# A change to a kernel

A Trainium2 kernel in raw Bass. Each change is traced through the code before it is run; then its result is given, and at the end why.

## The kernel

This version passes the check below. Parts that the changes do not touch are left out, as marked.

~~~python
from contextlib import ExitStack
import numpy as np
import concourse.bass as bass
from concourse import mybir
F32 = mybir.dt.float32
F32R = mybir.dt.float32r
BF16 = mybir.dt.bfloat16
I32 = mybir.dt.int32
U32 = mybir.dt.uint32
ALU = mybir.AluOpType
ACT = mybir.ActivationFunctionType
AX = mybir.AxisListType.X
P = 128
BATCH, SEQ, D = 4, 1024, 256
DT = D // P
T = SEQ // P
NT = BATCH * T
HEADS, DH = 16, 16
# ... lines 19 to 21 left out
EXPERTS, FF = 4, 1024
SLOTS = NT + EXPERTS - 1
# ... lines 24 to 27 left out
IN_PROJ = 2 * INNER + 2 * STATE + MHEADS
# ... lines 29 to 43 left out
    def __init__(self, eng, sem, base=0):
        self.eng, self.sem, self.base, self.n = eng, sem, base, 0
    def __call__(self, ins, wait=True):
# ... lines 47 to 53 left out
    step(nc.vector.memset(var_eps, 0.0), wait=False)
# ... lines 55 to 59 left out
def attention(nc, X, C, A):
    HALF = T // 2
# ... lines 62 to 128 left out
    BANK = {e: i % BANKS for i, e in enumerate(entries)}
    BY_DVE = [e for e in entries if e[0] in ("lora", "out")]
    BY_ACT = [e for e in entries if e[0] in ("xt", "qk", "v", "max")]
    PIECES = [e for e in entries if e[0] != "chunk"]
# ... lines 133 to 140 left out
    with ExitStack() as held, ExitStack() as ctx:
        sems = Semaphores(nc, held)
        def sb(name, shape, dt=F32):
            return ctx.enter_context(nc.sbuf_tensor("a_" + name, shape, dt))
        def sem(name):
            return sems("a_" + name)
        ps_e = ctx.enter_context(nc.psum_tensor("a_ps_e", [P, 2, 2, 512], F32))
        ps_m = ctx.enter_context(nc.psum_tensor("a_ps_m", [P, BANKS, 512], F32))
# ... lines 149 to 167 left out
        mean_var = sb("mean_var", [P, NT, 2])
        var_eps = sb("var_eps", [P, NT])
        rstd = sb("rstd", [P, NT])
        xn = sb("xn", [P, HALF, D])
# ... lines 172 to 182 left out
        stats = C["stats"]
        scr = [nc.dram_tensor(f"a_scr_{n}", (2, HEADS // 2, 4, DH, SEQ), F32, kind="Internal").ap() for n in "qk"]
        sums_d = nc.dram_tensor("a_sums", (2, 2, 2, GROUP, 512), F32, kind="Internal").ap()
        w_in, x_in, tables_in = sem("w_in"), [sem(f"x_in{b}") for b in range(BATCH)], sem("tables_in")
        dve_step, pool_step, wt_ps, wt_sb, scr_ready, scr_filled = (
            sem(n) for n in ("dve_step", "pool_step", "wt_ps", "wt_sb", "scr_ready", "scr_filled"))
        var_ready, rstd_ready, picked_ready, selected, ones_ready = (
            sem(n) for n in ("var_ready", "rstd_ready", "picked_ready", "selected", "ones_ready"))
        xn_ready, piece_ps, piece_act, piece_dve = (
            sem(n) for n in ("xn_ready", "piece_ps", "piece_act", "piece_dve"))
# ... lines 193 to 204 left out
        def rows(r):
# ... lines 206 to 208 left out
        def _(sp):
# ... lines 210 to 234 left out
            def keep(blk, i):
                sp.wait_ge(low_ready, 4 * blk + i + 1)
                n, half = i % 2, i // 2
                to = scr[n][blk % 2, :, :, :, half * 512:(half + 1) * 512]
# ... lines 239 to 251 left out
            def divide(U, c):
                B = U // 2
# ... lines 254 to 288 left out
        def _(dve):
# ... lines 290 to 302 left out
            def moments(b):
                for t in range(b * T, (b + 1) * T):
                    step(nc.vector.bn_stats(stats[:, t], X[:, t]), wait=t + 1 == (b + 1) * T)
                for t in range(b * T, (b + 1) * T):
                    step(nc.vector.bn_aggr(mean_var[:, t], stats[:, t]), wait=t + 1 == (b + 1) * T)
                nc.vector.tensor_scalar(var_eps[:, b * T:(b + 1) * T], mean_var[:, b * T:(b + 1) * T, 1], LN_EPS, None,
                                        ALU.add).then_inc(var_ready, 1)
            def norm(b, t):
                if t == 0:
                    dve.wait_ge(rstd_ready, b + 1)
                if t == 0 and b >= 1:
                    dve.wait_ge(piece_ps, PIECE_NO["xt", b - 1, 3] + 1)
                if t == HALF:
                    dve.wait_ge(piece_ps, PIECE_NO["xt", b, 1] + 1)
                nc.vector.tensor_scalar(xn[:, t % HALF], X[:, b * T + t], mean_var[:, b * T + t, 0:1],
                                        rstd[:, b * T + t:b * T + t + 1], ALU.subtract, ALU.mult).then_inc(xn_ready, 1)
# ... lines 319 to 325 left out
            def add_out(b, i):
                e = "out", b, i
                dve.wait_ge(piece_ps, PIECE_NO[e] + 1)
                to = X[:, b * T + 2 * i:b * T + 2 * i + 2]
                nc.vector.tensor_tensor(to, to, ps_m[:, BANK[e]].rearrange("p (t d) -> p t d", t=2), ALU.add
                                        ).then_inc(piece_dve, 1)
            def maxima(k0, k1):
                for k in range(k0, k1):
                    p, (i, c, r) = k // NC, CHUNKS[k % NC]
                    bank, w = BANK["chunk", k], width(k)
# ... lines 336 to 394 left out
        def _(pool):
# ... lines 396 to 446 left out
            def scale(B, c):
# ... lines 448 to 510 left out
        def _(act):
            def evacuate(e):
                act.wait_ge(piece_ps, PIECE_NO[e] + 1)
                what, k, i = e[0], e[1], e[-1]
                bank = ps_m[:, BANK[e]]
                if what == "xt":
                    if k >= 1 and i == 0:
                        act.wait_ge(piece_ps, max(PIECE_NO["qk", 2 * k - 1, 3], PIECE_NO["v", k - 1, 3]) + 1)
                    nc.scalar.copy(x_t[:, i % 2, i // 2 * 512:i // 2 * 512 + 512], bank).then_inc(piece_act, 1)
                elif what == "qk":
                    if k >= 1:
                        act.wait_ge(low_ready, 4 * (k - 1) + i + 1)
                    nc.scalar.copy(raw[:, i], bank).then_inc(piece_act, 1)
                elif what == "v":
# ... lines 525 to 528 left out
                    to = vals[:, k % 2, 2 * i:2 * i + 2].rearrange("p t (h c) -> p t h c", c=17)[:, :, 0:HEADS, 0:DH]
                    nc.scalar.copy(to, bank.rearrange("p (t h d) -> p t h d", t=2, h=HEADS)).then_inc(piece_act, 1)
                else:
                    if k >= 2:
                        act.wait_ge(rows_in[(k - 2) % BUFS], 32 * ((k - 2) // BUFS + 1))
                    nc.scalar.copy(less_t[:, k % 2], bank[0:2 * T, 0:P]).then_inc(piece_act, 1)
            def round_high(blk, i):
# ... lines 536 to 540 left out
                nc.scalar.copy(high[:, i % 2].bitcast(F32R), raw[:, i]).then_inc(high_ready, 1)
            def take_sums(U, c):
# ... lines 543 to 546 left out
                nc.scalar.copy(acc[:, c], ps_a[:]).then_inc(acc_sb, 1)
# ... lines 548 to 555 left out
            for m in range(4):
                act.wait_ge(wt_ps, m + 1)
                nc.scalar.copy(w_t[:, m], ps_e[:, m // 2, m % 2, :].rearrange("p (t d) -> p t d", t=DT)).then_inc(wt_sb, 1)
            for m in range(4):
                act.wait_ge(wt_ps, 5 + m)
                nc.scalar.copy(b_t[:, m], ps_e[0:64, m // 2, m % 2, 0:D]).then_inc(wt_sb, 1)
# ... lines 562 to 593 left out
        def _(pe):
            ident = C["ident"]
            pe.wait_ge(w_in, 16 * 12)
# ... lines 597 to 618 left out
            def low_rank(b, m):
                bank = bank_of(("lora", b, m))
# ... lines 621 to 627 left out
            def turn_x(b, i):
                bank = bank_of(("xt", b, i))
                d, half = i % 2, i // 2
                pe.wait_ge(xn_ready, b * T + half * HALF + HALF)
# ... lines 632 to 634 left out
            def project(blk, i):
                bank = bank_of(("qk", blk, i))
# ... lines 637 to 643 left out
            def values(b, i):
                bank = bank_of(("v", b, i))
# ... lines 646 to 652 left out
            def project_out(b, i):
                bank = bank_of(("out", b, i))
# ... lines 655 to 662 left out
            def turn_less(p):
                bank = bank_of(("max", p))
                pe.wait_ge(less_ready, p + 1)
                nc.tensor.transpose(bank[0:2 * T, 0:P], less[:, p % 2], ident).then_inc(piece_ps, 1)
# ... lines 667 to 679 left out
            def scores(k):
                p, (i, c, r) = k // NC, CHUNKS[k % NC]
                bank = bank_of(("chunk", k))
                if k % NC == 0:
                    pe.wait_ge(pair_in[p % BUFS], 32 * (p // BUFS + 1))
                w = width(k)
                nc.tensor.matmul(bank[:, 0:w], q_st[rows(r), p % BUFS, i * P:(i + 1) * P],
                                 k_st[rows(r), p % BUFS, 512 * c:512 * c + w], start=True, stop=True).then_inc(score_ps, 1)
            def shifted(U, n):
# ... lines 689 to 737 left out
def routed_ffn(nc, X, C, F, name):
    FT = FF // P
    HALVES = 2
    PER = NT // HALVES
    XE = 4
    MARKS = 3
    with ExitStack() as held, ExitStack() as ctx:
        sems = Semaphores(nc, held)
        def sb(n, shape, dt=F32):
            return ctx.enter_context(nc.sbuf_tensor(name + n, shape, dt))
        def sem(n):
            return sems(name + n)
        ps_g = ctx.enter_context(nc.psum_tensor(name + "ps_g", [P, 2, 512], F32))
        ps_u = ctx.enter_context(nc.psum_tensor(name + "ps_u", [P, 2, 512], F32))
        ps_h = ctx.enter_context(nc.psum_tensor(name + "ps_h", [P, 2, 512], F32))
        ps_x = ctx.enter_context(nc.psum_tensor(name + "ps_x", [P, 512], F32))
        ps_y = ctx.enter_context(nc.psum_tensor(name + "ps_y", [P, 512], F32))
        w_gu = sb("w_gu", [P, EXPERTS, DT, 2, FF])
        w_hi = sb("w_hi", [P, EXPERTS, DT, 2 * FF], F32R)
        w_d = sb("w_d", [P, EXPERTS, FT, D])
        w_r = sb("w_r", [P, DT, 32])
        lanes = sb("lanes", [P, 1 + P])
        b_r = sb("b_r", [P, EXPERTS])
        mean_var = sb("mean_var", [P, NT, 2])
# ... lines 762 to 767 stand in the diff
        hot = sb("hot", [P, NT, EXPERTS])
        taken = sb("taken", [P, NT])
        hot_b = sb("hot_b", [P, NT, EXPERTS], BF16)
        before_b = sb("before_b", [P, P], BF16)
        ones_b = sb("ones_b", [P, P], BF16)
        ones = sb("ones", [P, NT])
        upto = sb("upto", [P, NT, EXPERTS])
        place = sb("place", [P, NT, EXPERTS])
# ... lines 776 to 780 left out
        part_w = sb("part_w", [P, 3, NT])
        part_b = sb("part_b", [P, 3, NT], BF16)
        owner = sb("owner", [P, 2, SLOTS])
        owner_i = sb("owner_i", [P, SLOTS], I32)
        marks = sb("marks", [P, 2, MARKS, SLOTS])
        token = sb("token", [P, SLOTS])
        token_i = sb("token_i", [P, SLOTS], U32)
        scale = sb("scale", [P, SLOTS])
        xe_stats = sb("xe_stats", [P, 2, 6])
        xe_mv = sb("xe_mv", [P, 2, 2])
        xe_ve = sb("xe_ve", [P, 2])
# ... lines 792 to 819 stand in the diff
            sem(n) for n in ("spread", "rs_ready", "xe_normed", "xe_ps", "xe_sb", "xe_split"))
        gate_ps, gate_sb, up_ps, hid_ready, ht_ps, ht_lo, ht_hi, y_ps, row_sb = (
            sem(n) for n in ("gate_ps", "gate_sb", "up_ps", "hid_ready", "ht_ps", "ht_lo", "ht_hi", "y_ps", "row_sb"))
        def fetches(k, n):
            return 16 * (F["turn"] * len(range(k, SLOTS, XE)) + len(range(k, n, XE)))
        def sends(k, n):
# ... lines 826 to 833 stand in the diff
        block = ctx.enter_context(nc.Block())
        @block.sync
        def _(sp):
            sp.wait_ge(cleared, 1)
# ... lines 838 to 849 stand in the diff
            if F["turn"] == 0:
                for k in range(2):
                    sp.wait_ge(sent[k], sends(k, SLOTS))
                back = y_rows.rearrange("(t p) d -> p t d", p=P)
                for b in range(BATCH):
                    sp.dma_start(X[:, b * T:(b + 1) * T], back[:, b * T:(b + 1) * T]).then_inc(returned[b], 16)
        @block.vector
# ... lines 857 to 862 stand in the diff
            def moments(b):
                for t in range(b * T, (b + 1) * T):
                    step(nc.vector.bn_stats(C["stats"][:, t], X[:, t]), wait=t + 1 == (b + 1) * T)
                for t in range(b * T, (b + 1) * T):
# ... lines 867 to 899 stand in the diff
            step(nc.vector.tensor_scalar(hot[:], logits[:], 0.0, None, ALU.is_equal))
            step(nc.vector.tensor_copy(taken[:], hot[:, :, 0]))
            for e in range(1, EXPERTS):
# ... lines 903 to 911 stand in the diff
                step(nc.vector.tensor_tensor_scan(upto[:, :, e], ones[:], totals[:, :, e], 0.0, ALU.mult, ALU.add),
                     wait=e + 1 == EXPERTS)
            step(nc.vector.tensor_tensor(place[:], upto[:], totals, ALU.subtract))
            step(nc.vector.tensor_tensor(place[:], place[:], ps_g[:, 0, 0:P].rearrange("p (t e) -> p t e", e=EXPERTS),
                                         ALU.add))
            step(nc.vector.tensor_tensor(over[:], upto[:, NT - 1, :].unsqueeze(2).to_broadcast([P, EXPERTS, NT]),
                                         C["tile_tokens"].unsqueeze(1).to_broadcast([P, EXPERTS, NT]), ALU.is_gt))
            step(nc.vector.tensor_reduce(tiles[:], over[:], AX, ALU.add))
# ... lines 920 to 932 left out
            dve.wait_ge(saved, 16 * BATCH)
            wide = [P, NT, SLOTS]
            step(nc.vector.tensor_tensor(at_slot[:, :, 0], slot[:].unsqueeze(2).to_broadcast(wide),
                                         C["slot_no"].unsqueeze(1).to_broadcast(wide), ALU.is_equal))
            step(nc.vector.tensor_tensor(at_slot[:, :, 1], at_slot[:, :, 0],
                                         C["tile_tokens"].unsqueeze(2).to_broadcast(wide), ALU.mult), wait=False)
            nc.vector.tensor_scalar(at_slot[:, :, 2], at_slot[:, :, 0], lanes[:, 0:1], None, ALU.mult).then_inc(slot_ready, 1)
            for q in range(4):
                some = slice(q * T, (q + 1) * T)
# ... lines 942 to 945 left out
            for e in range(2, EXPERTS):
                step(nc.vector.tensor_scalar(owner[:, 1, :], C["slot_no"], first[:, e:e + 1], None, ALU.is_ge))
                step(nc.vector.tensor_tensor(owner[:, 0, :], owner[:, 0, :], owner[:, 1, :], ALU.add))
            nc.vector.tensor_copy(owner_i[:], owner[:, 0, :]).then_inc(owner_ready, 1)
            dve.wait_ge(token_ps, 1)
            step(nc.vector.tensor_copy(marks[:, 0], ps_g[:, 0, 0:MARKS * SLOTS].rearrange("p (m s) -> p m s", m=MARKS)))
            step(nc.vector.tensor_scalar(token[:], marks[:, 0, 0], -float(NT * P), float(NT * P), ALU.mult, ALU.add))
# ... lines 953 to 969 stand in the diff
                step(nc.vector.bn_aggr(xe_mv[:, j % 2], xe_stats[:, j % 2]))
                nc.vector.tensor_scalar(xe_ve[:, j % 2:j % 2 + 1], xe_mv[:, j % 2, 1:2], LN_EPS, None, ALU.add
                                        ).then_inc(spread, 1)
            def center(j):
                dve.wait_ge(rs_ready, j + 1)
                if j >= 2:
                    dve.wait_ge(xe_ps, j - 1)
                nc.vector.tensor_scalar(xe_n[:, j % 2], xe[:, j % XE], xe_mv[:, j % 2, 0:1], xe_rs[:, j % 2:j % 2 + 1],
                                        ALU.subtract, ALU.mult).then_inc(xe_normed, 1)
            def take(j):
                dve.wait_ge(xe_ps, j + 1)
                nc.vector.tensor_copy(xe_hi[:], ps_x[:, 0:D]).then_inc(xe_sb, 1)
# ... lines 982 to 984 left out
            def combine(j):
                dve.wait_ge(up_ps, j + 1)
                dve.wait_ge(gate_sb, j + 1)
                nc.vector.tensor_tensor(hid, gate, ps_u[:].rearrange("p b f -> p (b f)"), ALU.mult
                                        ).then_inc(hid_ready, 1)
            def hidden(j):
                dve.wait_ge(ht_ps, j + 1)
                nc.vector.tensor_copy(hid_t[:, 0:512], ps_h[:, 0]).then_inc(ht_lo, 1)
            def result(j):
                dve.wait_ge(y_ps, j + 1)
                if j >= 2:
# ... lines 996 to 1014 stand in the diff
                if j >= 1:
                    result(j - 1)
                if j + 2 < SLOTS:
                    center(j + 2)
            result(SLOTS - 1)
            if F["turn"] == 0:
                for b in range(BATCH):
                    dve.wait_ge(returned[b], 16)
                    for t in range(b * T, (b + 1) * T):
                        last = nc.vector.bn_stats(C["stats"][:, t], X[:, t])
# ... lines 1025 to 1035 stand in the diff
                nc.gpsimd.indirect_dma_start(
                    out=xe[:, j % XE], out_offset=None, in_=x_rows,
                    in_offset=bass.IndirectOffsetOnAxis(ap=token_i[:, j:j + 1], axis=0),
                    bounds_check=NT * P - 1, oob_is_err=False).then_inc(fetched[j % XE], 16)
            def send(j):
                pool.wait_ge(row_sb, j + 1)
                nc.gpsimd.indirect_dma_start(
                    out=y_rows, out_offset=bass.IndirectOffsetOnAxis(ap=token_i[:, j:j + 1], axis=0),
                    in_=rows[:, j % 2], in_offset=None, bounds_check=NT * P - 1, oob_is_err=False
                    ).then_inc(sent[j % 2], 16)
            def root(j):
                pool.wait_ge(spread, j + 1)
                if j >= 2:
                    pool.wait_ge(xe_normed, j - 1)
                inverse_root(nc, xe_rs[:, j % 2:j % 2 + 1], xe_ve[:, j % 2:j % 2 + 1], C).then_inc(rs_ready, 1)
# ... lines 1051 to 1064 stand in the diff
                if j + 2 < SLOTS:
                    root(j + 2)
                if j >= 1:
                    send(j - 1)
                if j + 3 < SLOTS:
                    fetch(j + 3)
            send(SLOTS - 1)
            for k in range(2):
# ... lines 1073 to 1097 stand in the diff
                if j >= 1:
                    act.wait_ge(hid_ready, j)
                nc.scalar.activation(gate, ps_g[:].rearrange("p b f -> p (b f)"), ACT.Silu).then_inc(gate_sb, 1)
            def hidden(j):
                act.wait_ge(ht_ps, j + 1)
                nc.scalar.copy(hid_t[:, 512:1024], ps_h[:, 1]).then_inc(ht_hi, 1)
            for j in range(SLOTS):
                activate(j)
                hidden(j)
        @block.tensor
# ... lines 1108 to 1125 stand in the diff
                                                stop=(d == DT - 1), tile_position=(0, 32 * u))
# ... lines 1127 to 1143 stand in the diff
            pe.wait_ge(hot_ready, 1)
# ... lines 1145 to 1166 stand in the diff
                    pe.wait_ge(xe_split, j)
                for d in range(DT):
                    last = nc.tensor.transpose(ps_x[:, d * P:(d + 1) * P], xe_n[:, j % 2, d * P:(d + 1) * P], ident)
                last.then_inc(xe_ps, 1)
# ... lines 1171 to 1177 stand in the diff
                        high = w_hi[:, bass.ds(e, 1), :, col:col + 512]
                        low = w_gu[:, bass.ds(e, 1), :, k, c * 512:(c + 1) * 512].bitcast(F32R)
                        terms = [(xe_hi, high), (xe_hi, low), (xe_lo, high)]
                        for n, (x, w) in enumerate(terms):
                            if x is xe_lo and col == 0:
                                pe.wait_ge(xe_split, j + 1)
                            for d in range(DT):
                                last = nc.tensor.matmul(ps[:, c], x[:, d * P:(d + 1) * P],
                                                        w[:, :, d].rearrange("p a f -> p (a f)"),
                                                        start=(n == d == 0), stop=(n == len(terms) - 1 and d == DT - 1))
                    last.then_inc(done, 1)
            def down(j, e):
                pe.wait_ge(ht_lo, j + 1)
# ... lines 1191 to 1196 stand in the diff
                    last = nc.tensor.matmul(ps_y[:, 0:D], hid_t[:, f * P:(f + 1) * P],
                                            w_d[:, bass.ds(e, 1), f].rearrange("p a d -> p (a d)"), start=(f == 0),
                                            stop=(f == FT - 1))
                last.then_inc(y_ps, 1)
            def turn_hidden(j):
                pe.wait_ge(hid_ready, j + 1)
                for f in range(FT):
                    last = nc.tensor.transpose(ps_h[:, f // 4, (f % 4) * P:(f % 4 + 1) * P], hid[:, f * P:(f + 1) * P],
                                               ident)
                last.then_inc(ht_ps, 1)
            def expert_of(j):
                return pe.value_load(owner_i[0:1, j:j + 1], min_val=0, max_val=EXPERTS - 1)
# ... lines 1209 to 1214 stand in the diff
                    turn(j + 1)
                turn_hidden(j)
            down(SLOTS - 1, expert_of(SLOTS - 1))
        ctx.close()
        sems.clear(name)
def mamba(nc, X, C, M):
    ZT = INNER // P
    with ExitStack() as ctx:
        def sb(n, shape, dt=F32):
            return ctx.enter_context(nc.sbuf_tensor("m_" + n, shape, dt))
        def sem(n):
            return C["sems"]("m_" + n)
        def ps(n, banks=1):
            return ctx.enter_context(nc.psum_tensor("m_ps_" + n, [P, banks, 512], F32))
        ps_r, ps_t, ps_b, ps_y, ps_o, ps_s, ps_z = ps("r", 2), ps("t"), ps("b"), ps("y"), ps("o"), ps("s"), ps("z")
        w_in = sb("w_in", [P, DT, IN_PROJ])
# ... lines 1231 to 1240 left out
        mean_var = sb("mean_var", [P, NT, 2])
        var_eps = sb("var_eps", [P, NT])
        rstd = sb("rstd", [P, NT])
        xn = sb("xn", [P, 2, D])
        xn_t = sb("xn_t", [P, DT, SEQ])
# ... lines 1246 to 1270 left out
        loaded, fixed, step_done, act_fixed, stats_ready, rstd_ready, stats_step = (
            sem(n) for n in ("loaded", "fixed", "step_done", "act_fixed", "stats_ready", "rstd_ready", "stats_step"))
        xn_ready, xn_added, xt_ps, xt_sb, conv_ps, pre_ready, conv_ready, xbc_ready = (
            sem(n) for n in ("xn_ready", "xn_added", "xt_ps", "xt_sb", "conv_ps", "pre_ready", "conv_ready", "xbc_ready"))
        z_ps, z_ready, dt_ps, dt_step, dt_exp, dta_ready, sums_ps, sums_ready, exps_ready = (
            sem(n) for n in ("z_ps", "z_ready", "dt_ps", "dt_step", "dt_exp", "dta_ready", "sums_ps", "sums_ready",
                             "exps_ready"))
        turned_ps, gram_ps, decay_ps, b_ready, decay_ready, mix_ready, xdt_ready, xds_ready = (
            sem(n) for n in ("turned_ps", "gram_ps", "decay_ps", "b_ready", "decay_ready", "mix_ready", "xdt_ready",
                             "xds_ready"))
        diag_ps, off_ps, state_ps, state_ready, y_sum, gate_step, y_ready, sq_ready, mean_ready, rms_ready = (
            sem(n) for n in ("diag_ps", "off_ps", "state_ps", "state_ready", "y_sum", "gate_step", "y_ready",
                             "sq_ready", "mean_ready", "rms_ready"))
        yt_ps, yt_sb, out_ps, x_added, off_used = (sem(n) for n in ("yt_ps", "yt_sb", "out_ps", "x_added", "off_used"))
# ... lines 1285 to 1288 left out
        def _(sp):
            sp.dma_start(w_in[:], M["w_in"].rearrange("(t p) e -> p t e", p=P)).then_inc(loaded, 16)
            sp.dma_start(w_out[:], M["w_out"].rearrange("(t p) d -> p t d", p=P)).then_inc(loaded, 16)
            with nc.allow_non_contiguous_dma(reason="a few hundred words of parameters"):
                sp.dma_start(norm_w[:], M["norm_w"].rearrange("(t p) -> p t", p=P)).then_inc(loaded, 16)
                sp.dma_start(conv_b[:], M["conv_b"].rearrange("(t p) -> p t", p=P)).then_inc(loaded, 16)
                sp.dma_start(conv_w[:], M["conv_w"].rearrange("(t p) k -> p t k", p=P)).then_inc(loaded, 16)
            sp.dma_start(dt_bias[:], spread(M["dt_bias"])).then_inc(loaded, 16)
            sp.dma_start(a_neg[:, 0], spread(M["A_log"])).then_inc(loaded, 16)
            sp.dma_start(skip[:], spread(M["D"])).then_inc(loaded, 16)
            sp.wait_ge(loaded, 16 * 8)
# ... lines 1300 to 1308 left out
        def _(dve):
            row_stats(nc, Steps(dve, stats_step), [], C["stats"], mean_var, var_eps[:], stats_ready)
            dve.wait_ge(loaded, 16 * 8)
            step = Steps(dve, fixed)
            step(nc.vector.tensor_copy(ident_b[:], C["ident"]))
# ... lines 1314 to 1321 left out
            dve.wait_ge(rstd_ready, 1)
            NSTEP = CT * (TAPS - 2) + 7 + 2 + T
            with dve.Fori(0, BATCH) as b:
                step = Steps(dve, step_done, b * NSTEP)
                for t in range(T):
                    if t >= 2:
                        dve.wait_ge(xt_ps, b * T + t - 1)
                        dve.wait_ge(xn_added, b * T + t - 1)
                    nc.vector.tensor_scalar(xn[:, t % 2], x_tile(b, t), mean_var[:, bass.ds(b * T + t, 1), 0],
                                            rstd[:, bass.ds(b * T + t, 1)], ALU.subtract, ALU.mult
                                            ).then_inc(xn_ready, 1)
# ... lines 1333 to 1342 left out
                def flat(w):
# ... lines 1344 to 1347 left out
                nc.vector.scalar_tensor_tensor(flat(e), flat(v), -1.0, flat(v), ALU.mult, ALU.max).then_inc(dt_step, 1)
                dve.wait_ge(dt_exp, b * 2 + 1)
                nc.vector.tensor_scalar(u, e, 1.0, None, ALU.add).then_inc(dt_step, 1)
# ... lines 1351 to 1361 left out
                dve.wait_ge(sums_ps, b + 1)
# ... lines 1363 to 1365 left out
                nc.vector.tensor_tensor(acs[:, 1], two[:, 1], acs[:, 0], ALU.subtract).then_inc(sums_ready, 1)
# ... lines 1367 to 1369 left out
                def front(t):
                    N = b * T + t
                    dve.wait_ge(turned_ps, N + 1)
# ... lines 1373 to 1384 left out
                def middle(t):
# ... lines 1386 to 1394 left out
                    nc.vector.tensor_tensor(state[:], state[:], by_head(ps_s[:, 0]), ALU.add).then_inc(state_ready, 1)
                    dve.wait_ge(off_used, N + 1)
                    dve.wait_ge(diag_ps, N + 1)
                    nc.vector.tensor_tensor(y[:, t % 2], y[:, t % 2], by_head(ps_y[:, 0]), ALU.add).then_inc(y_sum, 1)
# ... lines 1399 to 1403 left out
                def last(t):
# ... lines 1405 to 1408 left out
                    nc.vector.scalar_tensor_tensor(x_tile(b, t), ps_z[:, 0, 0:D], rms[:], x_tile(b, t), ALU.mult,
                                                   ALU.add).then_inc(x_added, 1)
# ... lines 1411 to 1426 left out
        def _(pool):
            pool.wait_ge(stats_ready, 1)
            inverse_root(nc, rstd[:], var_eps[:], C).then_inc(rstd_ready, 1)
            with pool.Fori(0, BATCH) as b:
                for t in range(T):
                    pool.wait_ge(xn_ready, b * T + t + 1)
                    nc.gpsimd.tensor_tensor(x_tile(b, t), x_tile(b, t), xn[:, t % 2], ALU.add).then_inc(xn_added, 1)
                def weigh(t):
# ... lines 1435 to 1437 left out
                    nc.gpsimd.tensor_tensor(xds[:], xdt[:], heads(e_rest[:, t]), ALU.mult).then_inc(xds_ready, 1)
# ... lines 1439 to 1447 left out
                for t in range(T):
# ... lines 1449 to 1453 left out
                    nc.gpsimd.tensor_tensor(y[:, t % 2], y[:, t % 2], xskip[:, t % 2], ALU.add).then_inc(gate_step, 1)
                    pool.wait_ge(gate_step, N + 1)
                    nc.gpsimd.tensor_tensor(y[:, t % 2], y[:, t % 2], by_head(z_act[:, t]), ALU.mult).then_inc(y_ready, 1)
# ... lines 1457 to 1460 left out
        def _(act):
# ... lines 1462 to 1464 left out
            with act.Fori(0, BATCH) as b:
# ... lines 1466 to 1474 left out
                def channels(n):
                    c = ORDER[n]
                    for k, bank in enumerate((ps_y, ps_o)):
# ... lines 1478 to 1482 left out
                        nc.scalar.activation(conv[:, n % 2, 512 * k:512 * (k + 1)], bank[:, 0], ACT.Identity,
                                             scale=conv_w[:, c, 3:4], bias=conv_b[:, c:c + 1]).then_inc(pre_ready, 1)
# ... lines 1485 to 1530 left out
                def turned(t):
                    N = b * T + t
                    act.wait_ge(yt_ps, N + 1)
                    if t >= 1:
                        act.wait_ge(out_ps, N)
                    nc.scalar.copy(y_t[:], ps_y[:, 0]).then_inc(yt_sb, 1)
# ... lines 1537 to 1549 left out
        def _(pe):
            ident = C["ident"]
            pe.wait_ge(loaded, 16 * 8)
            pe.wait_ge(fixed, 4 + ZT + 1)
            with pe.Fori(0, BATCH) as b:
# ... lines 1555 to 1569 left out
                for n, c in enumerate(ORDER):
# ... lines 1571 to 1585 left out
                    if n == 0:
                        pe.wait_ge(dta_ready, b + 1)
                        flat = dta[:].rearrange("p t h -> p (t h)")
# ... lines 1589 to 1691 left out
def program(nc, I, out, phases):
    with ExitStack() as ctx:
        X = ctx.enter_context(nc.sbuf_tensor("x_res", [P, NT, D], F32))
        table = ctx.enter_context(nc.sbuf_tensor("table", [P, CONSTS], F32))
        C = {
# ... lines 1697 to 1705 left out
        C["stats"] = ctx.enter_context(nc.sbuf_tensor("row_statistics", [P, NT, 6], F32))
        C["sems"] = Semaphores(nc, ctx)
        C["begun"] = begun = ctx.enter_context(nc.semaphore("begun"))
# ... lines 1709 to 1720 left out
def phase_ffn(which):
    def phase(nc, X, C, I, out):
        F = {k: I["L0_ffn_" + k] for k in ("Wr", "br", "Wg", "Wu", "Wd")}
        F["lanes"] = I["const_lanes"]
        F["x_rows"] = nc.dram_tensor(which + "x_rows", (NT * P, D), F32, kind="Internal").ap()
        F["turn"] = ("g1_", "g2_").index(which)
        F["y_rows"] = (nc.dram_tensor(which + "y_rows", (NT * P, D), F32, kind="Internal").ap() if F["turn"] == 0
# ... lines 1728 to 1734 left out
def kernel(**inputs):
# ... lines 1736 to 1739 left out
    I = {k: nc.dram_tensor(k, a.shape, mybir.dt.from_np(a.dtype), kind="ExternalInput").ap()
# ... lines 1741 to 1744 left out
~~~

## The check

Each version is built for the chip and then run in the instruction-level simulator with its race detector on. The run must end, and the outputs must be finite and agree with the reference within bounds. A version can fail by a data race, a semaphore race, a deadlock, NaN or inf, wrong values, a read of memory that it has not written, or a refusal by the build. The simulator fills memory that was never written with NaN and refuses most reads of bytes that still belong to an earlier tile. The race detector takes semaphore waits and drains, with what follows from them, as order. Queue order serves between TensorE's matmuls and transposes, except in the row-tile case below; on another engine it does not order a compute instruction's write after an earlier compute instruction's read, whatever the distance. It also counts as data races, when nothing orders them, two engines on one PSUM bank and 32-partition quadrant, reads included; two matmuls from different row tiles of one tiling mode into one bank and quadrant; and two Pool instructions in which different Q7 cores both read or both write the same 16 partitions, the cores being counted from each operand's start partition. A wait on an engine's compute instruction covers its earlier compute instructions. Most reads of SBUF or PSUM bytes last written under another tensor's name are refused, padding included.

## Change 1, to the kernel above

~~~diff
--- before.py
+++ after.py
@@ -762,6 +762,8 @@
         var_eps = sb("var_eps", [P, NT])
         rstd = sb("rstd", [P, NT])
         logits = sb("logits", [P, NT, EXPERTS])
+        w_sums = sb("w_sums", [P, EXPERTS])
+        shift = sb("shift", [P, NT, EXPERTS])
         best = sb("best", [P, NT])
         expd = sb("expd", [P, NT, EXPERTS])
         top_w = sb("top_w", [P, NT])
@@ -792,28 +794,30 @@
         xe_rs = sb("xe_rs", [P, 2])
         later = w_d[:].rearrange("p e f d -> p (e f d)")
         xn_t = later[:, 0:4096].rearrange("p (a g q) -> p a g q", a=DT, g=4)
-        xn = later[:, 4096:5120].rearrange("p (a d) -> p a d", a=4)
-        logits_t = later[:, 5120:5632]
+        logits_t = later[:, 4096:4608]
+        ones_f = later[:, 4608:4608 + P]
         flat = X[:].rearrange("p t d -> p (t d)")
         at_row = flat[:, 0:2048].bitcast(BF16).rearrange("p (t c) -> p t c", c=P)
-        at_slot = flat[:, 2048:2048 + NT * MARKS * SLOTS].bitcast(BF16).rearrange(
-            "p (t m s) -> p t m s", t=NT, m=2 * MARKS)
-        gate, hid, hid_t = (flat[:, FF * k:FF * (k + 1)] for k in range(3))
-        free = 2048 + NT * MARKS * SLOTS
+        free = 2048 + NT * (MARKS + 1) * SLOTS // 2
+        at_slot = flat[:, 2048:free].bitcast(BF16).rearrange("p (t m s) -> p t m s", t=NT, m=MARKS + 1)
+        hid_t = flat[:, 0:FF]
+        rows = flat[:, FF:FF + 2 * D].rearrange("p (a d) -> p a d", a=2)
         xe = flat[:, free:free + XE * D].rearrange("p (a d) -> p a d", a=XE)
         xe_n = flat[:, free + XE * D:free + (XE + 2) * D].rearrange("p (a d) -> p a d", a=2)
-        rows = flat[:, free + (XE + 2) * D:free + (XE + 4) * D].rearrange("p (a d) -> p a d", a=2)
+        gate, hid = (flat[:, free + (XE + 2) * D + FF * k:free + (XE + 2) * D + FF * (k + 1)] for k in range(2))
         xe_hi = sb("xe_hi", [P, D], F32R)
         xe_lo = sb("xe_lo", [P, D], F32R)
         warm = sb("warm", [P, 1])
-        loaded, saved, cleared, w_in, wd_in = (sem(n) for n in ("loaded", "saved", "cleared", "w_in", "wd_in"))
+        loaded, saved, cleared, wd_in = (sem(n) for n in ("loaded", "saved", "cleared", "wd_in"))
+        w_in = [sem(f"w_in{e}") for e in range(EXPERTS)]
+        sums_ps, sums_taken = sem("sums_ps"), sem("sums_taken")
         step_done, var_ready, rstd_ready = (sem(n) for n in ("step_done", "var_ready", "rstd_ready"))
-        xn_ready, xt_ps, xt_sb, logits_ps, logits_sb, turned_ps, shifted, exp_ready = (
-            sem(n) for n in ("xn_ready", "xt_ps", "xt_sb", "logits_ps", "logits_sb", "turned_ps", "shifted", "exp_ready"))
+        xt_ps, xt_sb, logits_ps, logits_sb, turned_ps, shifted, exp_ready = (
+            sem(n) for n in ("xt_ps", "xt_sb", "logits_ps", "logits_sb", "turned_ps", "shifted", "exp_ready"))
         hot_ready, rank_ps, owner_ready, row_ready, slot_ready, weight_ready, token_ps, scale_ps, token_ready = (
             sem(n) for n in ("hot_ready", "rank_ps", "owner_ready", "row_ready", "slot_ready", "weight_ready", "token_ps",
                              "scale_ps", "token_ready"))
-        hi_ready, lo_dve, lo_pool, used = (sem(n) for n in ("hi_ready", "lo_dve", "lo_pool", "used"))
+        hi_ready, lo_ready, scale_ready = (sem(n) for n in ("hi_ready", "lo_ready", "scale_ready"))
         fetched = [C["sems"](f"rows_fetched{k}") for k in range(XE)]
         sent = [C["sems"](f"rows_sent{k}") for k in range(2)]
         spread, rs_ready, xe_normed, xe_ps, xe_sb, xe_split = (
@@ -826,8 +830,6 @@
             return 16 * (F["turn"] * len(range(k, SLOTS, 2)) + len(range(k, n, 2)))
         returned = [sem(f"returned{b}") for b in range(BATCH)]
         PIECES = [(e, d) for e in range(EXPERTS) for d in range(DT)]
-        BY_DVE = [(0, 1), (1, 1), (2, 1), (3, 1)]
-        BY_POOL = [x for x in PIECES if x not in BY_DVE]
         def columns(e):
             return w_gu[:, e].rearrange("p t k f -> p t (k f)")
         x_rows, y_rows = F["x_rows"], F["y_rows"]
@@ -838,12 +840,12 @@
             sp.dma_start(w_r[:, :, 0:EXPERTS], F["Wr"].rearrange("(t p) e -> p t e", p=P)).then_inc(loaded, 16)
             sp.dma_start(b_r[:], F["br"].rearrange("(a e) -> a e", a=1).to_broadcast([P, EXPERTS])).then_inc(loaded, 16)
             sp.dma_start(lanes[:], F["lanes"]).then_inc(loaded, 16)
+            for e in range(EXPERTS):
+                for k, w in enumerate(("Wg", "Wu")):
+                    sp.dma_start(w_gu[:, e, :, k], F[w][e].rearrange("(t p) f -> p t f", p=P)).then_inc(w_in[e], 16)
             tiled = x_rows.rearrange("(t p) d -> p t d", p=P)
             for b in range(BATCH):
                 sp.dma_start(tiled[:, b * T:(b + 1) * T], X[:, b * T:(b + 1) * T]).then_inc(saved, 16)
-            for e in range(EXPERTS):
-                for k, w in enumerate(("Wg", "Wu")):
-                    sp.dma_start(w_gu[:, e, :, k], F[w][e].rearrange("(t p) f -> p t f", p=P)).then_inc(w_in, 16)
             sp.wait_ge(turned_ps, HALVES)
             for e in range(EXPERTS):
                 sp.dma_start(w_d[:, e], F["Wd"][e].rearrange("(t p) d -> p t d", p=P)).then_inc(wd_in, 16)
@@ -857,6 +859,7 @@
         def _(dve):
             step = Steps(dve, step_done)
             nc.vector.memset(w_r[:], 0.0).then_inc(cleared, 1)
+            nc.vector.memset(ones_f, 1.0).then_inc(cleared, 1)
             step(nc.vector.memset(ones_b[:], 1.0), wait=False)
             step(nc.vector.memset(ones[:], 1.0), wait=False)
             step(nc.vector.tensor_copy(before_b[:], C["before"]))
@@ -867,33 +870,40 @@
                     step(nc.vector.bn_aggr(mean_var[:, t], C["stats"][:, t]), wait=t + 1 == (b + 1) * T)
                 nc.vector.tensor_scalar(var_eps[:, b * T:(b + 1) * T], mean_var[:, b * T:(b + 1) * T, 1], LN_EPS, None,
                                         ALU.add).then_inc(var_ready, 1)
-            def norm(t):
-                if t >= 4:
-                    dve.wait_ge(xt_ps, t // 4)
-                nc.vector.tensor_scalar(xn[:, t % 4], X[:, t], mean_var[:, t, 0:1], rstd[:, t:t + 1], ALU.subtract,
-                                        ALU.mult).then_inc(xn_ready, 1)
             def lower(n):
-                e, d = BY_DVE[n]
-                dve.wait_ge(hi_ready, e + 1)
+                e, d = PIECES[n]
+                dve.wait_ge(hi_ready, n + 1)
                 nc.vector.tensor_tensor(columns(e)[:, d].bitcast(F32R), columns(e)[:, d], w_hi[:, e, d].bitcast(F32),
-                                        ALU.subtract).then_inc(lo_dve, 1)
-            moments(0)
-            moments(1)
+                                        ALU.subtract).then_inc(lo_ready, 1)
             for b in range(BATCH):
-                dve.wait_ge(rstd_ready, b + 1)
-                for t in range(b * T, (b + 1) * T):
-                    norm(t)
-                if b + 2 < BATCH:
-                    moments(b + 2)
+                moments(b)
             def all_experts(v):
                 return v.unsqueeze(2).to_broadcast([P, NT, EXPERTS])
+            dve.wait_ge(sums_ps, 1)
+            nc.vector.tensor_copy(w_sums[:], ps_y[:, 0:EXPERTS]).then_inc(sums_taken, 1)
+            dve.wait_ge(sums_taken, 1)
             dve.wait_ge(loaded, 48)
-            for h in range(HALVES):
+            dve.wait_ge(rstd_ready, BATCH)
+            per_tile = [P, NT, EXPERTS]
+            step(nc.vector.tensor_tensor(var_eps[:], mean_var[:, :, 0], rstd[:], ALU.mult))
+            step(nc.vector.tensor_tensor(shift[:], all_experts(var_eps[:]), w_sums[:].unsqueeze(1).to_broadcast(per_tile),
+                                         ALU.mult))
+            step(nc.vector.tensor_tensor(shift[:], b_r[:].unsqueeze(1).to_broadcast(per_tile), shift[:], ALU.subtract))
+            def scores(h):
+                some = slice(h * PER, (h + 1) * PER)
                 dve.wait_ge(turned_ps, h + 1)
                 step(nc.vector.tensor_tensor(
-                    logits[:, h * PER:(h + 1) * PER].rearrange("p (u k) e -> p u k e", k=4),
+                    logits[:, some].rearrange("p (u k) e -> p u k e", k=4),
                     (ps_x, ps_y)[h][:].rearrange("p (k u c) -> p u k c", k=4, u=4)[:, :, :, 0:EXPERTS],
-                    b_r[:].unsqueeze(1).unsqueeze(1).to_broadcast([P, 4, 4, EXPERTS]), ALU.add))
+                    rstd[:, some].rearrange("p (u k) -> p u k", k=4).unsqueeze(3).to_broadcast([P, 4, 4, EXPERTS]),
+                    ALU.mult))
+                step(nc.vector.tensor_tensor(logits[:, some], logits[:, some], shift[:, some], ALU.add))
+            for n in range(2):
+                lower(n)
+            scores(0)
+            for n in range(2, 4):
+                lower(n)
+            scores(1)
             step(nc.vector.tensor_reduce(best[:], logits[:], AX, ALU.max))
             nc.vector.tensor_tensor(logits[:], logits[:], all_experts(best[:]), ALU.subtract).then_inc(shifted, 1)
             dve.wait_ge(shifted, 1)
@@ -903,9 +913,6 @@
                 step(nc.vector.tensor_tensor(hot[:, :, e], hot[:, :, e], taken[:], ALU.is_gt))
                 step(nc.vector.tensor_tensor(taken[:], hot[:, :, e], taken[:], ALU.add))
             nc.vector.tensor_copy(hot_b[:], hot[:]).then_inc(hot_ready, 1)
-            dve.wait_ge(exp_ready, 1)
-            step(nc.vector.tensor_reduce(best[:], expd[:], AX, ALU.add))
-            step(nc.vector.reciprocal(top_w[:], best[:]))
             dve.wait_ge(rank_ps, 1)
             totals = ps_g[:, 1, 0:P].rearrange("p (t e) -> p t e", e=EXPERTS)
             for e in range(EXPERTS):
@@ -953,17 +960,25 @@
             step(nc.vector.tensor_tensor(token[:], token[:], marks[:, 0, 1], ALU.add))
             step(nc.vector.tensor_tensor(token[:], token[:], marks[:, 0, 2], ALU.add))
             nc.vector.tensor_copy(token_i[:], token[:]).then_inc(token_ready, 1)
-            step(nc.vector.tensor_copy(part_b[:, 0], top_w[:]))
-            step(nc.vector.tensor_tensor(part_w[:, 0], top_w[:], part_b[:, 0], ALU.subtract))
-            step(nc.vector.tensor_copy(part_b[:, 1], part_w[:, 0]))
-            step(nc.vector.tensor_tensor(part_w[:, 1], part_w[:, 0], part_b[:, 1], ALU.subtract))
-            step(nc.vector.tensor_copy(part_b[:, 2], part_w[:, 1]))
-            for m in range(3):
-                nc.vector.tensor_tensor(at_slot[:, :, MARKS + m], at_slot[:, :, 0],
-                                        part_b[:, m].unsqueeze(2).to_broadcast(wide), ALU.mult
-                                        ).then_inc(weight_ready, 1)
-            for n in range(len(BY_DVE)):
-                lower(n)
+            def weights():
+                dve.wait_ge(exp_ready, 1)
+                step(nc.vector.tensor_reduce(best[:], expd[:], AX, ALU.add))
+                step(nc.vector.reciprocal(top_w[:], best[:]))
+                step(nc.vector.tensor_copy(part_b[:, 0], top_w[:]))
+                step(nc.vector.tensor_tensor(part_w[:, 0], top_w[:], part_b[:, 0], ALU.subtract))
+                step(nc.vector.tensor_copy(part_b[:, 1], part_w[:, 0]))
+                step(nc.vector.tensor_tensor(part_w[:, 1], part_w[:, 0], part_b[:, 1], ALU.subtract))
+                step(nc.vector.tensor_copy(part_b[:, 2], part_w[:, 1]))
+                for m in range(3):
+                    nc.vector.tensor_tensor(at_slot[:, :, 1 + m], at_slot[:, :, 0],
+                                            part_b[:, m].unsqueeze(2).to_broadcast(wide), ALU.mult
+                                            ).then_inc(weight_ready, 1)
+            def scales():
+                dve.wait_ge(scale_ps, 1)
+                step(nc.vector.tensor_copy(marks[:, 1], ps_y[:, 0:MARKS * SLOTS].rearrange("p (m s) -> p m s", m=MARKS)))
+                step(nc.vector.tensor_tensor(scale[:], marks[:, 1, 0], marks[:, 1, 1], ALU.add))
+                nc.vector.tensor_tensor(scale[:], scale[:], marks[:, 1, 2], ALU.add).then_inc(scale_ready, 1)
+                dve.wait_ge(scale_ready, 1)
             def stats(j):
                 dve.wait_ge(fetched[j % XE], fetches(j % XE, j + 1))
                 step(nc.vector.bn_stats(xe_stats[:, j % 2], xe[:, j % XE]))
@@ -996,19 +1011,20 @@
                     dve.wait_ge(sent[j % 2], sends(j % 2, j))
                 nc.vector.scalar_tensor_tensor(rows[:, j % 2], ps_y[:, 0:D], scale[:, j:j + 1], xe[:, j % XE], ALU.mult,
                                                ALU.add).then_inc(row_sb, 1)
-            for j in range(2):
-                stats(j)
-                center(j)
-            dve.wait_ge(scale_ps, 1)
-            step(nc.vector.tensor_copy(marks[:, 1], ps_g[:, 1, 0:MARKS * SLOTS].rearrange("p (m s) -> p m s", m=MARKS)))
-            step(nc.vector.tensor_tensor(scale[:], marks[:, 1, 0], marks[:, 1, 1], ALU.add))
-            nc.vector.tensor_tensor(scale[:], scale[:], marks[:, 1, 2], ALU.add).then_inc(used, 1)
-            dve.wait_ge(used, 1)
+            for n in range(4, len(PIECES)):
+                lower(n)
+            stats(0)
+            center(0)
+            stats(1)
             take(0)
+            center(1)
+            weights()
             for j in range(SLOTS):
                 if j + 2 < SLOTS:
                     stats(j + 2)
                 combine(j)
+                if j == 0:
+                    scales()
                 if j + 1 < SLOTS:
                     take(j + 1)
                 hidden(j)
@@ -1025,11 +1041,6 @@
                 step(last)
         @block.gpsimd
         def _(pool):
-            def lower(n):
-                e, d = BY_POOL[n]
-                pool.wait_ge(hi_ready, e + 1)
-                nc.gpsimd.tensor_tensor(columns(e)[:, d].bitcast(F32R), columns(e)[:, d], w_hi[:, e, d].bitcast(F32),
-                                        ALU.subtract).then_inc(lo_pool, 1)
             def fetch(j):
                 if j >= XE:
                     pool.wait_ge(row_sb, j - XE + 1)
@@ -1051,14 +1062,10 @@
             for b in range(BATCH):
                 pool.wait_ge(var_ready, b + 1)
                 inverse_root(nc, rstd[:, b * T:(b + 1) * T], var_eps[:, b * T:(b + 1) * T], C).then_inc(rstd_ready, 1)
-            for n in range(2):
-                lower(n)
             pool.wait_ge(saved, 16 * BATCH)
             pool.wait_ge(token_ready, 1)
             for j in range(3):
                 fetch(j)
-            for n in range(2, len(BY_POOL)):
-                lower(n)
             root(0)
             root(1)
             for j in range(SLOTS):
@@ -1073,25 +1080,36 @@
                 pool.wait_ge(sent[k], sends(k, SLOTS))
         @block.scalar
         def _(act):
-            def raise_high(e):
-                act.wait_ge(w_in, 16 * 2 * EXPERTS)
-                nc.scalar.copy(w_hi[:, e], columns(e)).then_inc(hi_ready, 1)
-            for g in range(2 * HALVES * 2):
+            def raise_high(n):
+                e, d = PIECES[n]
+                act.wait_ge(w_in[e], 32)
+                nc.scalar.copy(w_hi[:, e, d], columns(e)[:, d]).then_inc(hi_ready, 1)
+            def turned(g):
                 act.wait_ge(xt_ps, g + 1)
                 if g >= 4:
                     act.wait_ge(logits_ps, 1)
-                bank = (ps_g, ps_u)[g % 2]
-                nc.scalar.copy(xn_t[:, :, g % 4], bank[:]).then_inc(xt_sb, 1)
-                if g % 4 == 3:
-                    h = g // 4
-                    act.wait_ge(logits_ps, h + 1)
-                    if h >= 1:
-                        act.wait_ge(turned_ps, h)
-                    nc.scalar.copy(logits_t, ps_h[:, h]).then_inc(logits_sb, 1)
+                nc.scalar.copy(xn_t[:, :, g % 4], (ps_g, ps_u)[g % 2][:]).then_inc(xt_sb, 1)
+            def take_logits(h):
+                act.wait_ge(logits_ps, h + 1)
+                if h >= 1:
+                    act.wait_ge(turned_ps, h)
+                nc.scalar.copy(logits_t, ps_h[:, h]).then_inc(logits_sb, 1)
+            for g in range(4):
+                turned(g)
+            raise_high(0)
+            take_logits(0)
+            turned(4)
+            raise_high(1)
+            turned(5)
+            raise_high(2)
+            turned(6)
+            turned(7)
+            raise_high(3)
+            take_logits(1)
+            for n in range(4, len(PIECES)):
+                raise_high(n)
             act.wait_ge(shifted, 1)
             nc.scalar.activation(expd[:], logits[:], ACT.Exp).then_inc(exp_ready, 1)
-            for e in range(EXPERTS):
-                raise_high(e)
             nc.scalar.activation(warm[:], ones[:, 0:1], ACT.Silu)
             def activate(j):
                 act.wait_ge(gate_ps, j + 1)
@@ -1108,18 +1126,21 @@
         def _(pe):
             ident = C["ident"]
             def turn_group(g):
-                pe.wait_ge(xn_ready, 4 * g + 4)
                 if g >= 2:
                     pe.wait_ge(xt_sb, g - 1)
                 bank = (ps_g, ps_u)[g % 2]
                 for t in range(4):
                     for d in range(DT):
-                        last = nc.tensor.transpose(bank[:, d, t * P:(t + 1) * P], xn[:, t, d * P:(d + 1) * P], ident)
+                        last = nc.tensor.transpose(bank[:, d, t * P:(t + 1) * P], X[:, 4 * g + t, d * P:(d + 1) * P], ident)
                 last.then_inc(xt_ps, 1)
+            def sum_weights():
+                pe.wait_ge(cleared, 2)
+                pe.wait_ge(loaded, 48)
+                for d in range(DT):
+                    last = nc.tensor.matmul(ps_y[:, 0:32], ones_f, w_r[:, d], start=(d == 0), stop=(d == DT - 1))
+                last.then_inc(sums_ps, 1)
             def route(h):
                 pe.wait_ge(xt_sb, 4 * h + 4)
-                if h == 0:
-                    pe.wait_ge(loaded, 48)
                 for d in range(DT):
                     for u in range(4):
                         last = nc.tensor.matmul(ps_h[32 * u:32 * u + 32, h, :], w_r[:, d], xn_t[:, d, u], start=(d == 0),
@@ -1127,17 +1148,21 @@
                 last.then_inc(logits_ps, 1)
             def turn_logits(h):
                 pe.wait_ge(logits_sb, h + 1)
+                if h == 1:
+                    pe.wait_ge(sums_taken, 1)
                 for k in range(4):
                     last = nc.tensor.transpose((ps_x, ps_y)[h][:, k * P:(k + 1) * P], logits_t[:, k * P:(k + 1) * P],
                                                ident)
                 last.then_inc(turned_ps, 1)
-            for g in range(4):
+            for g in range(2):
+                turn_group(g)
+            sum_weights()
+            for g in range(2, 4):
                 turn_group(g)
             route(0)
-            for g in range(4, 6):
-                turn_group(g)
+            turn_group(4)
             turn_logits(0)
-            for g in range(6, 8):
+            for g in range(5, 8):
                 turn_group(g)
             route(1)
             turn_logits(1)
@@ -1145,22 +1170,17 @@
             oh = hot_b[:].rearrange("p t e -> p (t e)")
             nc.tensor.matmul(ps_g[:, 0, 0:P], before_b[:], oh, start=True, stop=True)
             nc.tensor.matmul(ps_g[:, 1, 0:P], ones_b[:], oh, start=True, stop=True).then_inc(rank_ps, 1)
-            def find(which, done):
+            def find(which, to, done):
                 for t in range(NT):
                     if which == 0 and t % T == 0:
                         pe.wait_ge(row_ready, t // T + 1)
-                    last = nc.tensor.matmul(ps_g[:, which, 0:MARKS * SLOTS], at_row[:, t],
-                                            at_slot[:, t, MARKS * which:MARKS * (which + 1)].rearrange("p m s -> p (m s)"),
+                    last = nc.tensor.matmul(to[:, 0:MARKS * SLOTS], at_row[:, t],
+                                            at_slot[:, t, which:which + MARKS].rearrange("p m s -> p (m s)"),
                                             start=(t == 0), stop=(t == NT - 1))
                 last.then_inc(done, 1)
             pe.wait_ge(slot_ready, 1)
-            find(0, token_ps)
-            pe.wait_ge(weight_ready, 3)
-            find(1, scale_ps)
+            find(0, ps_g[:, 0], token_ps)
             pe.wait_ge(owner_ready, 1)
-            pe.wait_ge(hi_ready, EXPERTS)
-            pe.wait_ge(lo_dve, len(BY_DVE))
-            pe.wait_ge(lo_pool, len(BY_POOL))
             def turn(j):
                 pe.wait_ge(xe_normed, j + 1)
                 if j >= 1:
@@ -1171,7 +1191,8 @@
             def up(j, e):
                 pe.wait_ge(xe_sb, j + 1)
                 if j == 0:
-                    pe.wait_ge(used, 1)
+                    pe.wait_ge(hi_ready, len(PIECES))
+                    pe.wait_ge(lo_ready, len(PIECES))
                 for k, ps, done in ((0, ps_g, gate_ps), (1, ps_u, up_ps)):
                     for c in range(FF // 512):
                         col = k * FF + c * 512
@@ -1191,6 +1212,7 @@
                 pe.wait_ge(ht_hi, j + 1)
                 if j == 0:
                     pe.wait_ge(wd_in, 16 * EXPERTS)
+                    pe.wait_ge(scale_ready, 1)
                 if j >= 1:
                     pe.wait_ge(row_sb, j)
                 for f in range(FT):
@@ -1209,6 +1231,9 @@
             turn(0)
             for j in range(SLOTS):
                 up(j, expert_of(j))
+                if j == 0:
+                    pe.wait_ge(weight_ready, 3)
+                    find(1, ps_y, scale_ps)
                 if j >= 1:
                     down(j - 1, expert_of(j - 1))
                 if j + 1 < SLOTS:
~~~

### Trace

1. Hunks in order.
 - Tiles: adds `w_sums` and `shift`.
 - Views: drops `xn`; `logits_t` moves to w_d words 4096:4608 and `ones_f` takes 4608:4736. `at_slot` shrinks to four planes, and `hid_t`, `rows`, `xe`, `xe_n`, `gate`, `hid` move inside X.
 - Semaphores: `w_in` becomes four; `sums_ps`, `sums_taken`, `lo_ready`, `scale_ready` are new; `xn_ready`, `lo_dve`, `lo_pool`, `used` go.
 - SP: weight loads move ahead of the x_rows save.
 - DVE: memset of `ones_f`, all moments first, normalisation folded into `scores`, every `lower` here, `weights()` and `scales()` moved late.
 - Pool: loses `lower`.
 - ACT: interleaves `raise_high(n)` with evacuations.
 - PE: transposes raw X, adds `sum_weights`, moves `find(1)` to ps_y after `up(0)`, moves the weight waits into `up`.

2. Layout of X, 32·256 = 8192 words. SLOTS = 35, so `free` = 2048 + 32·4·35/2 = 4288. `at_slot` is 2240 words = 4480 bf16 = 32·4·35, which fits its rearrange. `xe` is 4288:5312, `xe_n` 5312:5824, `gate` 5824:6848, `hid` 6848:7872. All lie below 8192, and the only overlap is `hid_t` 0:1024 and `rows` 1024:1536 on `at_row` 0:2048.

3. Can `hid_t` or `rows` overwrite `at_row` before `find(1)` reads it? PE order at j = 0 is `up(0)`, `find(1, ps_y, scale_ps)`, `turn(1)`, `turn_hidden(0)`. Both `hidden(0)` copies wait `ht_ps` 1, raised by the last transpose after `find`. A wait on an engine's compute instruction covers its earlier compute instructions. `rows` waits `y_ps`, later still. Closed.

4. PE now reads X itself; who overwrites X? `at_row` and `at_slot` are written by DVE after `scores(1)` waited `turned_ps` 2, and PE issues that after all eight `turn_group`s. DVE also waits `saved` 64. Pool's fetches wait `saved` and `token_ready`. `gate` waits `gate_ps`, whose `up(0)` waits `xe_sb` from DVE. X is not written in the block before these, and `moments` reads it at the start with no wait of its own either.

5. Plane reuse: `weights()` rewrites planes 1 and 2, which `find(0)` reads as `which:which + MARKS` = 0:3. DVE waited `token_ps` 1 before, so those reads and the earlier plane writes are finished. `find(1)` reads 1:4, written by the three `1 + m` products, and PE waits `weight_ready` 3. Plane 0 stays intact.

6. `sum_weights`: `ones_f` is 128×128 of 1.0, `w_r[:, d]` is 32 columns, so ps_y[:, 0:32] holds column sums on every partition. PE waits `cleared` 2 and `loaded` 48. SP's `cleared >= 1` is met by the first DVE memset, of `w_r`, which is the one it needs; the second is queued behind it. The w_d load overwriting `ones_f` waits `turned_ps` 2, after `sum_weights` in PE order. Both are views of w_d, so the name matches.

7. Arithmetic: `shift` = b − mean·rstd·Σw; logits = rstd·(x·w) + shift, the expansion of the normalised product. For h = 0, the PSUM column k·128 + 32u + e carries tile 4u + k; `rstd` viewed as (u k) names the same tile. `var_eps` is overwritten after `rstd_ready` 4, so Pool's reads are finished. Each dependent op goes through `step` with its default wait. One PSUM input per instruction is within the Trainium skill's VectorE rule.

8. PSUM banks. ps_y: `sum_weights`, DVE copy, then `turn_logits(1)` behind `sums_taken` 1; `scores(1)` reads; `find(1)` follows `weight_ready`, a later DVE instruction; `scales` reads after `scale_ps`; `down(0)` waits `scale_ready`. ps_g: DVE's reads of ranks and bank 0 marks precede `take(0)`, whose `xe_sb` guards `up(0)`, so losing `used` opens nothing. ps_x: `scores(0)` precedes `center(0)`, which gates `turn(0)`. The PSUM page of the Trainium skill makes any two engines on one bank and quadrant a collision; each such pair here has a wait.

9. Front-end deadlock? ACT does turned 0–3, `raise_high(0)`, `take_logits(0)`, turned 4. PE does groups 0–3 with the sums between, `route(0)`, group 4 (needs `xt_sb` 3), `turn_logits(0)` (needs `logits_sb` 1). `raise_high(0)` needs `w_in[0]` 32, issued by SP without depending on ACT. Groups 5–7 need `xt_sb` 4, 5, 6, all supplied. `take_logits(1)` needs `logits_ps` 2 and `turned_ps` 1. `turned(4)` rewrites `xn_t` slot 0 only after `logits_ps` 1. DVE's `lower(0..3)` need `hi_ready` up to 4, which ACT raises before its `shifted` wait. No cycle.

10. Back end. DVE runs `lower(4..7)`, `stats(0)`, `center(0)`, `stats(1)`, `take(0)`, `center(1)`, `weights()`. `center(0)` needs `rs_ready` 1 from `root(0)` on `spread` 1; `root(1)` then meets `spread` 2. `take(0)` needs `turn(0)`, which needs `xe_normed` 1. `weights` needs `exp_ready`, and ACT's exp follows eight `raise_high`s with no DVE wait but `shifted`. At j = 0, `combine(0)`, then `scales()` waits `scale_ps`, preceded only by `up(0)` and `weight_ready` 3. `take(1)` follows; `turn(1)` has `xe_normed` 2. `down(0)` runs after `up(1)`, when `scale_ready` is up. For j = 17 and j = 34 the loops are as before.

11. Weight split: `lower(n)` writes `columns(e)[:, d]` in place after `hi_ready` n + 1, covering ACT's read of that piece. PE waits `hi_ready` 8 and `lo_ready` 8 in `up(0)`, and every piece is counted once (8 pieces). `w_in[e]` 32 is two loads of 16, its own semaphore per expert, so partial counts cannot mix.

12. Does the delayed reduction of `best` and `expd` clash with lines 920–932? Those lines are left out; the printed ones show no writer of `expd` between. Space grows 16 + 512 bytes; the full total cannot be formed, since the table width is not printed.

13. Forecast: nothing found fails. The riskiest new access is the `hid_t`/`rows` overlay on `at_row`, closed by `turn_hidden(0)` standing behind `find(1)` on PE with `ht_ps` waited by both writers. A pass is expected, with residual risk in the altered rounding of the routing logits and in left-out lines.

Verdict before the run: it passes the check (chance of passing: 83 in 100).

### Result

The version passed the check. It also gave the right result on a Trainium2 chip.

## Why change 1 passed

A near version failed with a data race:

~~~text
RaceCondition: Single-core race (core 0)
READ(x_res) without proper synchronization with prior op WRITE(x_res) which is Activation instruction #573, but this READ is only synchronized with Activation instructions through #571.
Prior Instruction I-11475 : ACT Activation wait:S[g1_gate_ps]>=1 out=[dt.float32@x_res_set:[[8192, 128], [1, 1024]]] in=[dt.float32@g1_ps_g_set:[[1024, 128], [1, 1024]], 0, 1, 0] func=ActivationFunctionType.Silu  update:S[g1_gate_sb]++1
[cut]
~~~

From that version to this one:

~~~diff
--- before.py
+++ after.py
@@ -799,11 +799,11 @@
         flat = X[:].rearrange("p t d -> p (t d)")
         at_row = flat[:, 0:2048].bitcast(BF16).rearrange("p (t c) -> p t c", c=P)
-        at_slot = flat[:, 2048:2048 + NT * MARKS * SLOTS].bitcast(BF16).rearrange(
-            "p (t m s) -> p t m s", t=NT, m=2 * MARKS)
-        gate, hid, hid_t = (flat[:, FF * k:FF * (k + 1)] for k in range(3))
-        free = 2048 + NT * MARKS * SLOTS
+        free = 2048 + NT * (MARKS + 1) * SLOTS // 2
+        at_slot = flat[:, 2048:free].bitcast(BF16).rearrange("p (t m s) -> p t m s", t=NT, m=MARKS + 1)
+        hid_t = flat[:, 0:FF]
+        rows = flat[:, FF:FF + 2 * D].rearrange("p (a d) -> p a d", a=2)
         xe = flat[:, free:free + XE * D].rearrange("p (a d) -> p a d", a=XE)
         xe_n = flat[:, free + XE * D:free + (XE + 2) * D].rearrange("p (a d) -> p a d", a=2)
-        rows = flat[:, free + (XE + 2) * D:free + (XE + 4) * D].rearrange("p (a d) -> p a d", a=2)
+        gate, hid = (flat[:, free + (XE + 2) * D + FF * k:free + (XE + 2) * D + FF * (k + 1)] for k in range(2))
         xe_hi = sb("xe_hi", [P, D], F32R)
         xe_lo = sb("xe_lo", [P, D], F32R)
@@ -971,5 +971,5 @@
                 step(nc.vector.tensor_copy(part_b[:, 2], part_w[:, 1]))
                 for m in range(3):
-                    nc.vector.tensor_tensor(at_slot[:, :, MARKS + m], at_slot[:, :, 0],
+                    nc.vector.tensor_tensor(at_slot[:, :, 1 + m], at_slot[:, :, 0],
                                             part_b[:, m].unsqueeze(2).to_broadcast(wide), ALU.mult
                                             ).then_inc(weight_ready, 1)
@@ -1176,5 +1176,5 @@
                         pe.wait_ge(row_ready, t // T + 1)
                     last = nc.tensor.matmul(to[:, 0:MARKS * SLOTS], at_row[:, t],
-                                            at_slot[:, t, MARKS * which:MARKS * (which + 1)].rearrange("p m s -> p (m s)"),
+                                            at_slot[:, t, which:which + MARKS].rearrange("p m s -> p (m s)"),
                                             start=(t == 0), stop=(t == NT - 1))
                 last.then_inc(done, 1)
~~~

The delicate place is `find(1, ps_y, scale_ps)`, which now follows `up(0)` on PE and still reads `at_row`, words 0:2048 of X. `up(0)` raises `gate_ps` after its gate half, so ACT's first Silu can write `gate` while PE is still on the up half, before `find(1)` reads.

In the near version `flat[:, FF * k:FF * (k + 1)]` put `gate` at 0:1024 and `hid` at 1024:2048, both inside `at_row`. The message names that Silu: wait `S[g1_gate_ps]>=1`, 1024 words written to `x_res`. The reading instruction is cut; it is likely a matmul of `find(1)`, which has no wait on that Silu. The same layout exposed `hid` to `combine(0)` after `up_ps`; not run.

Here `gate` is 5824:6848 and `hid` 6848:7872, beyond `at_slot`, which ends at 4288. Only `hid_t` and `rows` lie on `at_row`, and their writers wait `ht_ps` and `y_ps`, raised by PE instructions behind `find(1)`. The four-plane `at_slot` makes the room: with `free` at 5408, `gate` and `hid` in this order would end at 8992, past 8192.

In the kernel before the change the low `gate` was safe because `find(1, scale_ps)` stood ahead of `up(0)` on PE. The deciding rule is the checker's: a wait on an engine's compute instruction covers its earlier compute instructions, not its later ones.

The trace in hindsight. The forecast was right. Steps 2 and 3 decided it. Step 2 places `gate` and `hid` clear of `at_row` and names `hid_t` and `rows` as the only overlays; step 3 orders both behind `find(1)` through `ht_ps` and `y_ps`. Recounted, 2048 + 2240 = 4288 and the end at 7872 hold. Step 4 rested on left-out lines for the writes of `at_row`, and step 12 for lines 920 to 932 and the space total. The pass settles the space doubt for the build. Step 13's doubt on logit rounding is settled for the tested inputs, in the simulator and in the one chip run.

To carry over. When a read of an overlaid buffer moves behind a matmul group on PE, list every writer of those bytes and check whether the semaphore it waits on is raised before or after the moved read, including one raised midway through the group.
